# A change to a kernel

A Trainium2 kernel in Tile for eight cores. Each change is traced through the code before it is run; then its result is given, and at the end why.

## The inputs

From the reference program:

~~~python
kernel_name = 'mk_adaln_d1_jaxref_r4_e1bc7a'
_drawn_inputs = setup_float32
def setup_float32(seed: int=0):
    np.random.seed(seed)
    _w = jnp.asarray
    def _L0_attn_setup():
        import jax, jax.numpy as jnp
        import numpy as np
        B, S, HID = (4, 256, 256)
        H, D = (16, 64)
        NEG_INF = -10000000000.0
        def rope_alternate(inputs, position, min_timescale=1.0, max_timescale=10000.0):
            d = inputs.shape[-1]
            half = d // 2
            fraction = 2.0 * jnp.arange(half, dtype=jnp.float32) / d
            timescale = min_timescale * (max_timescale / min_timescale) ** fraction
            sinusoid = position[:, :, None, None] / timescale
            sin, cos = (jnp.sin(sinusoid), jnp.cos(sinusoid))
            first, second = jnp.split(inputs, 2, axis=-1)
            return jnp.concatenate([(first * cos - second * sin).astype(inputs.dtype), (second * cos + first * sin).astype(inputs.dtype)], axis=-1)
        key = jax.random.key(0)
        k1, k2, k3 = jax.random.split(key, 3)
        x = jax.random.normal(k1, (B, S, HID), dtype=jnp.float32)
        wqkv = jax.random.normal(k2, (HID, 3 * H * D), dtype=jnp.float32) * (1.0 / np.sqrt(HID))
        wo = jax.random.normal(k3, (H * D, HID), dtype=jnp.float32) * (1.0 / np.sqrt(H * D))
        return {'x': x, 'wqkv': wqkv, 'wo': wo}
    _L0_attn_in = _L0_attn_setup()
    def _L0_ffn_setup():
        import jax, jax.numpy as jnp
        import numpy as np
        NUM_EXPERTS = 8
        HIDDEN = 256
        FFN = 1024
        BATCH = 2
        SEQ = 512
        key = jax.random.key(0)
        k_x, k_g, k_u, k_d = jax.random.split(key, 4)
        scale_in = 1.0 / np.sqrt(HIDDEN)
        scale_mid = 1.0 / np.sqrt(FFN)
        return {'hidden_states': jax.random.normal(k_x, (BATCH, SEQ, HIDDEN), dtype=jnp.float32), 'Wg': jax.random.normal(k_g, (NUM_EXPERTS, HIDDEN, FFN), dtype=jnp.float32) * scale_in, 'Wu': jax.random.normal(k_u, (NUM_EXPERTS, HIDDEN, FFN), dtype=jnp.float32) * scale_in, 'Wd': jax.random.normal(k_d, (NUM_EXPERTS, FFN, HIDDEN), dtype=jnp.float32) * scale_mid}
    _L0_ffn_in = _L0_ffn_setup()
    _L0_c = _w((lambda *s: np.random.randn(*s).astype(np.float32) * 0.05)(8, 256))
    _L0_wmod = _w((lambda *s: np.random.randn(*s).astype(np.float32) * 0.05)(256, 6 * 256) * 256 ** (-0.5))
    _d = {'L0_attn_x': _L0_attn_in['x'], 'L0_attn_wqkv': _L0_attn_in['wqkv'], 'L0_attn_wo': _L0_attn_in['wo'], 'L0_ffn_Wg': _L0_ffn_in['Wg'], 'L0_ffn_Wu': _L0_ffn_in['Wu'], 'L0_ffn_Wd': _L0_ffn_in['Wd'], 'L0_c': _L0_c, 'L0_wmod': _L0_wmod}
    _x0 = _d['L0_attn_x']
    _d['L0_attn_x'] = jax.random.normal(jax.random.fold_in(jax.random.key(0), 1), (8, 512, 256), dtype=_x0.dtype)
    del _x0
    return _d
def setup_float32(seed=0):
    import zlib
    import numpy as np
    out = dict(_drawn_inputs(seed))
    spreads = {}
    factors = {}
    for name, (base, spread) in spreads.items():
        noise = np.random.default_rng([zlib.crc32(name.encode()), seed]).standard_normal(out[name].shape)
        drawn = base * np.exp(spread * noise) if base else spread * noise
        out[name] = jnp.asarray(drawn.astype(out[name].dtype))
    for name, factor in factors.items():
        out[name] = (out[name] * factor).astype(out[name].dtype)
    return out
def setup_inputs():
    return {k: jnp.asarray(v).astype(jnp.bfloat16) for k, v in setup_float32(0).items()}
~~~

## The kernel

This version passes the check below.

~~~python
import contextlib
import numpy as np
import ml_dtypes
import concourse.bass as bass
import concourse.tile as tile
from concourse import mybir
BF16 = mybir.dt.bfloat16
F32 = mybir.dt.float32
ALU = mybir.AluOpType
ACTF = mybir.ActivationFunctionType
P = 128
S = 512
NB = 4
HID = 256
KC = 2
H = 16
D = 64
FQ = H * D
E = 8
FFN = 1024
FT = FFN // P
EPS = 1e-5
def input_shard_spec():
    b = ("core_a", "core_b", "hbm")
    return {"L0_attn_x": (b, None, None), "L0_c": (b, None)}
def _rope_tables():
    half = D // 2
    fraction = 2.0 * np.arange(half, dtype=np.float64) / D
    timescale = 10000.0**fraction
    ang = np.arange(S, dtype=np.float64)[None, :] / timescale[:, None]
    cos, sin = np.cos(ang), np.sin(ang)
    ct = np.concatenate([cos] * 4, axis=0)
    st = np.concatenate([sin] * 4, axis=0)
    t = np.stack([ct, st, -st], axis=1).reshape(P, 3, 2, S // 2)
    return np.ascontiguousarray(t.transpose(0, 2, 1, 3)).reshape(P, 3 * S).astype(ml_dtypes.bfloat16)
class DstSplit:
    def __init__(self, parts):
        self.parts = parts
    def __getitem__(self, key):
        p, k, cols = key
        n = S // len(self.parts)
        a = cols.start // n
        return self.parts[a][p, k, cols.start - a * n : cols.stop - a * n]
def kernel(tc, ins, outs):
    nc = tc.nc
    x_d, wqkv_d, wo_d = ins["L0_attn_x"], ins["L0_attn_wqkv"], ins["L0_attn_wo"]
    wg_d, wu_d, wd_d = ins["L0_ffn_Wg"], ins["L0_ffn_Wu"], ins["L0_ffn_Wd"]
    c_d, wmod_d = ins["L0_c"], ins["L0_wmod"]
    out = outs[0]
    rope_d = nc.inline_tensor(_rope_tables(), name="rope_tables")
    with contextlib.ExitStack() as stack:
        stack.enter_context(tc.manual_schedule())
        cp = stack.enter_context(tc.sbuf_pool(name="const", bufs=1))
        ps = stack.enter_context(tc.psum_pool(name="ps", bufs=1))
        def bank(tag, shape, dtype, bufs=1):
            return ps.tile(shape, dtype, name=tag, tag=tag, bufs=bufs)
        x_sb = cp.tile([P, NB, HID], BF16, name="x_sb")
        c_sb = cp.tile([P, KC], BF16, name="c_sb")
        wmod_sb = cp.tile([P, KC, 6 * HID], BF16, name="wmod_sb", tag="W6")
        wqk_sb = cp.tile([P, KC, 2 * FQ], BF16, name="wqk_sb", tag="QK8")
        wv_sb = cp.tile([P, KC, FQ], BF16, name="wv_sb", tag="W4")
        rope_sb = cp.tile([P, 2, 3, S // 2], BF16, name="rope_sb")
        wo_sb = cp.tile([P, FT, HID], BF16, name="wo_sb")
        def load_x(eng, hb):
            eng.dma_start(out=x_sb[:, 2 * hb : 2 * hb + 2], in_=x_d[0, hb * 256 : (hb + 1) * 256].rearrange("(i p) d -> p i d", p=P))
        def load_wmod(eng, lo, hi):
            eng.dma_start(out=wmod_sb[:, :, lo:hi], in_=wmod_d[:, lo:hi].rearrange("(k p) f -> p k f", p=P))
        def load_wqkv(eng, lo, hi):
            dst = wqk_sb[:, :, lo:hi] if hi <= 2 * FQ else wv_sb[:, :, lo - 2 * FQ : hi - 2 * FQ]
            eng.dma_start(out=dst, in_=wqkv_d[:, lo:hi].rearrange("(k p) f -> p k f", p=P))
        def load_rope(a):
            nc.sync.dma_start(out=rope_sb[:, a], in_=rope_d[:, a * 3 * S // 2 : (a + 1) * 3 * S // 2].rearrange("p (t s) -> p t s", t=3))
        load_x(nc.sync, 0)
        nc.scalar.dma_start(out=c_sb[:], in_=c_d[0].rearrange("(k p) -> p k", p=P))
        load_wmod(nc.sync, 0, 512)
        load_wqkv(nc.sync, FQ, FQ + S)
        load_wqkv(nc.sync, 0, S)
        load_rope(0)
        load_x(nc.sync, 1)
        load_wqkv(nc.sync, FQ + S, 2 * FQ)
        load_wqkv(nc.sync, S, FQ)
        load_wqkv(nc.sync, 2 * FQ, 3 * FQ)
        load_wmod(nc.sync, 512, 1536)
        load_rope(1)
        nc.sync.dma_start(out=wo_sb[:], in_=wo_d.rearrange("(k p) f -> p k f", p=P))
        wg_sb = [cp.tile([P, KC, FFN], BF16, name=f"wg{e}") for e in range(E)]
        wu_sb = [cp.tile([P, KC, FFN], BF16, name=f"wu{e}") for e in range(E)]
        wd_sb = [cp.tile([P, FT, HID], BF16, name=f"wd{e}") for e in range(E)]
        def load_expert(e, what):
            dst, src = ((wg_sb, wg_d), (wu_sb, wu_d), (wd_sb, wd_d))[what]
            nc.sync.dma_start(out=dst[e][:], in_=src[e].rearrange("(k p) f -> p k f", p=P))
        for what in range(2):
            load_expert(0, what)
        wsrc = cp.tile([P, S], BF16, name="wsrc", tag="M1")
        def fill(tile_, n):
            for _ in range(n):
                nc.tensor.matmul(tile_[:], lhsT=wsrc[:, :P], rhs=wsrc[:, : tile_.shape[1]], start=True, stop=True)
        nc.vector.memset(wsrc[:], 0.0)
        ident = cp.tile([P, P], BF16, name="ident")
        nc.gpsimd.memset(ident[:], 0.0)
        nc.gpsimd.affine_select(out=ident[:], in_=ident[:], compare_op=ALU.not_equal, fill=1.0, base=0, pattern=[[-1, P]], channel_multiplier=1)
        mask = cp.tile([P, S], BF16, name="mask")
        nc.gpsimd.memset(mask[:], 0.0)
        nc.gpsimd.affine_select(out=mask[:, S - P : S], in_=mask[:, S - P : S], compare_op=ALU.is_ge, fill=-8e10, base=0, pattern=[[-1, P]], channel_multiplier=1)
        mhalf = cp.tile([P, NB], F32, name="mhalf")
        nc.gpsimd.memset(mhalf[:], -0.5)
        wk = stack.enter_context(tc.sbuf_pool(name="work", bufs=2))
        st = cp.tile([P, NB, 6], F32, name="st")
        mv = cp.tile([P, 2, NB, 2], F32, name="mv")
        rs = cp.tile([P, 2, NB], F32, name="rs")
        def layer_norm_T(src, blocks, dstT, which):
            layer_norm_stats(src, blocks, which)
            layer_norm_apply(src, blocks, dstT, which)
        def layer_norm_stats(src, blocks, which, later=False):
            b0, b1 = blocks[0], blocks[-1] + 1
            sbs = {b: wk.tile([P, 6], F32, name="bst", tag="bst") for b in blocks}
            for b in blocks:
                nc.vector.bn_stats(sbs[b][:], src[:, b, :])
            for b in blocks:
                nc.vector.bn_aggr(mv[:, which, b, :], sbs[b][:])
            nc.vector.tensor_scalar(rs[:, which, b0:b1], in0=mv[:, which, b0:b1, 1], scalar1=EPS, scalar2=None, op0=ALU.add)
            if later:
                return lambda: nc.gpsimd.tensor_tensor(rs[:, which, b0:b1], in0=rs[:, which, b0:b1], in1=mhalf[:, b0:b1], op=ALU.pow)
            nc.gpsimd.tensor_tensor(rs[:, which, b0:b1], in0=rs[:, which, b0:b1], in1=mhalf[:, b0:b1], op=ALU.pow)
        def layer_norm_xn(src, b, which):
            xn = wk.tile([P, HID], BF16, name="xn")
            nc.vector.tensor_scalar(xn[:], in0=src[:, b, :], scalar1=mv[:, which, b, 0:1], scalar2=rs[:, which, b : b + 1], op0=ALU.subtract, op1=ALU.mult)
            return xn
        def layer_norm_tr(xn, tag="mx", pad=0):
            if pad:
                fill(bank(tag, [P, S], F32, 2 if tag in "gu" else 1), pad)
            tp = bank(tag, [P, KC, P], BF16, 2 if tag in "gu" else 1)
            for k in range(KC):
                nc.tensor.transpose(tp[:, k, :], xn[:, k * P : (k + 1) * P], ident[:])
            return tp
        def layer_norm_x(src, b, which, tag="mx", pad=0):
            return layer_norm_tr(layer_norm_xn(src, b, which), tag, pad)
        def layer_norm_affine(tp, b, dstT, which, on_dve=False, split=False):
            for k in range(KC):
                if on_dve or (split and k == 1):
                    nc.vector.tensor_scalar(dstT[:, k, b * P : (b + 1) * P], in0=tp[:, k, :], scalar1=modT[which][:, 2 + k : 3 + k], scalar2=modT[which][:, k : k + 1], op0=ALU.mult, op1=ALU.add)
                    continue
                nc.scalar.activation(dstT[:, k, b * P : (b + 1) * P], tp[:, k, :], ACTF.Identity, scale=modT[which][:, 2 + k : 3 + k], bias=modT[which][:, k : k + 1])
        def layer_norm_apply(src, blocks, dstT, which, tag="mx"):
            for b in blocks:
                layer_norm_affine(layer_norm_x(src, b, which, tag), b, dstT, which)
        HS = S // 2
        qT = [cp.tile([P, H // 4, 2, HS], BF16, name=f"qT{a}", tag=f"qT{a}") for a in range(2)]
        kT = [cp.tile([P, H // 4, 2, HS], BF16, name=f"kT{a}") for a in range(2)]
        v_sb = [cp.tile([P, H, D + 1], BF16, name=f"v{b}", tag=f"v{b}") for b in range(NB)]
        for b in range(NB):
            nc.gpsimd.memset(v_sb[b][:, :, D : D + 1], 1.0)
        hT = [cp.tile([P, KC, HS], BF16, name=f"hT{a}") for a in range(2)]
        h2T = [cp.tile([P, KC, P], BF16, name=f"h2T{b}") for b in range(NB)]
        x1 = [cp.tile([P, HID], F32, name=f"x1{b}") for b in range(NB)]
        def qk_unit(a, which, tg, dve_add=False, tag="g"):
            dst, base = ((kT[a], FQ), (qT[a], 0))[which]
            A = bank(tag, [P, 2, HS], F32, 2)
            for s_ in range(2):
                c0 = base + (2 * tg + s_) * P
                for k in range(KC):
                    nc.tensor.matmul(A[:, s_, :], lhsT=wperm[:, k, c0 : c0 + P], rhs=hT[a][:, k, :], start=(k == 0), stop=(k == KC - 1))
            a_sb = wk.tile([P, 2, HS], BF16, name="a_sb", tag="hh", bufs=4)
            def evac():
                nc.scalar.copy(a_sb[:], A[:])
            def rope():
                t1 = wk.tile([P, 2, HS], BF16, name="t1", tag="s")
                t2 = wk.tile([P, 2, HS], BF16, name="t2", tag="u_sb")
                nc.vector.tensor_tensor(t1[:], in0=a_sb[:], in1=rope_sb[:, a, 0, :].unsqueeze(1).to_broadcast([P, 2, HS]), op=ALU.mult)
                nc.vector.tensor_tensor(t2[:], in0=a_sb[:], in1=rope_sb[:, a, 1:3, :], op=ALU.mult)
                (nc.vector if dve_add else nc.gpsimd).tensor_tensor(dst[:, tg, :, :], in0=t1[:], in1=t2[:, ::-1, :], op=ALU.add)
            return evac, rope
        def v_unit(b, hh, later=False, tag="g"):
            a = b // 2
            vp = bank(tag, [P, S], F32, 2)
            for k in range(KC):
                nc.tensor.matmul(vp[:], lhsT=hT[a][:, k, (b % 2) * P : (b % 2 + 1) * P], rhs=wv_sb[:, k, hh * S : (hh + 1) * S], start=(k == 0), stop=(k == KC - 1))
            def evac(eng=nc.scalar.copy):
                eng(v_sb[b][:, hh * 8 : (hh + 1) * 8, :D], vp[:].rearrange("p (h d) -> p h d", d=D))
            if later:
                return evac
            evac()
        by_head = {}
        def head_copy(name, src, lo, hi):
            if name not in by_head:
                if name == "q":
                    by_head[name] = cp.tile([P, H // 4, 2, HS], BF16, name="qR", tag="qT0")
                elif not by_head.get("kk"):
                    by_head["kk"] = cp.tile([P, 2, H // 4, 2, HS], BF16, name="kR", tag="QK8")
                    for a in range(2):
                        by_head[f"k{a}"] = by_head["kk"][:, a]
            dst = by_head[name]
            for j, s_ in order[lo:hi]:
                d0 = (j % 2) * 64 + s_ * 32
                (nc.sync.dma_start if name == "q" else nc.vector.tensor_copy)(out=dst[d0 : d0 + 32, :, j // 2, :], in_=src[j * 32 : j * 32 + 32, :, s_, :])
        order = [(j, s_) for j in range(4) for s_ in range(2)]
        GH = 4
        pads = {(0, 1): 1, (0, 3): 1}
        class Attn:
            def __init__(self, i, wide, late=99):
                self.i, self.W = i, (i + 1) * P
                self.done = 0
                self.wide, self.late = wide, late
                self.nmax = wk.tile([P, H], F32, name="nmax")
                self.rc = wk.tile([P, H], F32, name="rc")
                self.cx = wk.tile([P, H, D], BF16, name="cx", bufs=1)
                self.lgs, self.mls, self.pTs, self.cps, self.ctps = {}, {}, {}, {}, {}
            def mx(self, shape, dtype):
                return bank("acc" if self.wide and shape[1] == GH else "mx", shape, dtype)
            def lg(self, p):
                i, W = self.i, self.W
                if i == 0 and p in (1, 3):
                    banks = [bank(t, [P, S], F32) for t in ("mx", "acc")]
                elif i == 0 and p % 2:
                    banks = [bank("u", [P, S], F32, 2) for _ in range(2)]
                else:
                    banks = [bank(f"lg{o}", [P, S], F32) for o in range(2)]
                fill(banks[0], pads.get((i, p), 0))
                tg, j0 = p // 2, (p % 2) * 2
                if i >= 2:
                    for half in range(2):
                        c0, c1 = half * HS, min(W, (half + 1) * HS)
                        for o in range(2):
                            r0 = o * 64
                            nc.tensor.matmul(banks[o][:, c0:c1], lhsT=by_head["q"][r0 : r0 + 64, tg, p % 2, (i % 2) * P : (i % 2 + 1) * P], rhs=by_head[f"k{half}"][r0 : r0 + 64, tg, p % 2, : c1 - c0], start=True, stop=True, tile_position=(r0, 0))
                    self.lgs[p] = banks
                    return
                for half in range((i + 2) // 2):
                    c0, c1 = half * HS, min(W, (half + 1) * HS)
                    for s_ in range(2):
                        for o in range(2):
                            r0 = (j0 + o) * 32
                            nc.tensor.matmul(banks[o][:, c0:c1], lhsT=qT[i // 2][r0 : r0 + 32, tg, s_, (i % 2) * P : (i % 2 + 1) * P], rhs=kT[half][r0 : r0 + 32, tg, s_, : c1 - c0], start=(s_ == 0), stop=(s_ == 1), tile_position=(r0, 0))
                self.lgs[p] = banks
            def ttr(self, p):
                W = self.W
                if self.wide:
                    pair = wk.tile([P, 2, HS], F32, name="mlp", tag="ml")
                    tiles = [pair[:, o, :] for o in range(2)]
                else:
                    tiles = [wk.tile([P, S], F32, name="ml", tag="ml") for o in range(2)]
                for o, lg in enumerate(self.lgs.pop(p)):
                    h = 2 * p + o
                    nc.vector.tensor_tensor_reduce(out=tiles[o][:, :W], in0=lg[:, :W], in1=mask[:, S - W : S], scale=-0.125, scalar=3.0e38, op0=ALU.add, op1=ALU.min, accum_out=self.nmax[:, h : h + 1])
                    self.mls[h] = tiles[o]
            def ptr(self, g):
                tp = bank("u", [P, GH, P], BF16, 2)
                for j in range(GH):
                    nc.tensor.transpose(tp[:, j, :], self.prall[:, g * GH + j, :], ident[:])
                pT = wk.tile([P, GH, P], BF16, name="pT", tag="pT")
                nc.scalar.copy(pT[:], tp[:])
                self.pTs[g] = pT
            def ex(self, p, no_dma=False):
                i, W = self.i, self.W
                if p % 2 == 0:
                    if i > 0:
                        self.pr = wk.tile([P, GH, W], BF16, name="pr", tag="pr")
                    else:
                        if p == 0:
                            self.prall = wk.tile([P, H, W], BF16, name="prall", tag="pr")
                        self.pr = self.prall[:, 2 * p : 2 * p + GH, :]
                for o in range(2):
                    h = 2 * p + o
                    nc.scalar.activation(self.pr[:, h % GH, :], self.mls.pop(h)[:, :W], ACTF.Exp, scale=-1.0, bias=self.nmax[:, h : h + 1])
                if no_dma:
                    next_load(self, p)
                elif p % 2:
                    pT = wk.tile([P, GH * (i + 1), P], BF16, name="pT", tag="t" if self.i == 0 and p % 4 == 1 else "pT")
                    nc.sync.dma_start_transpose(pT[:], self.pr[:, :, :].rearrange("p g w -> p (g w)"))
                    next_load(self, p)
                    self.pTs[p // 2] = pT
            def pv(self, g, tag=None):
                i, pT = self.i, self.pTs.pop(g)
                cps = bank(tag, [P, GH, D + 1], F32, 2 if tag in "gu" else 1) if tag else self.mx([P, GH, D + 1], F32)
                for j in range(GH):
                    h = g * GH + j
                    for kb in range(i + 1):
                        nc.tensor.matmul(cps[:, j, :], lhsT=pT[:, j * (i + 1) + kb, :], rhs=v_sb[kb][:, h, :], start=(kb == 0), stop=(kb == i))
                self.cps[g] = cps
            def cxn(self, g):
                cps = self.cps.pop(g)
                sl = slice(g * GH, (g + 1) * GH)
                nc.vector.reciprocal(self.rc[:, sl], cps[:, :, D])
                nc.vector.tensor_tensor(self.cx[:, sl, :], in0=cps[:, :, :D], in1=self.rc[:, sl].unsqueeze(2).to_broadcast([P, GH, D]), op=ALU.mult)
            def ctp(self, g):
                cxf = self.cx[:].rearrange("p h d -> p (h d)")
                if self.wide and g == 3:
                    ctp = bank("acc", [P, 2, P], BF16)
                elif self.wide:
                    if g == 0:
                        self.ctall = bank("mx", [P, FT, P], BF16)
                    ctp = self.ctall[:, 2 * g : 2 * g + 2, :]
                else:
                    ctp = self.mx([P, 2, P], BF16)
                if g == 0:
                    self.cxT = wk.tile([P, FT, P], BF16, name="cxT", bufs=1)
                for k in range(2):
                    nc.tensor.transpose(ctp[:, k, :], cxf[:, (2 * g + k) * P : (2 * g + k + 1) * P], ident[:])
                self.ctps[g] = ctp
            def ctd(self, g):
                if g == 0:
                    self.cxT = wk.tile([P, FT, P], BF16, name="cxT", bufs=1)
                nc.sync.dma_start_transpose(self.cxT[:, 2 * g : 2 * g + 2, :], self.cx[:, g * GH : (g + 1) * GH, :].rearrange("p h d -> p (h d)"))
            def cte(self, g):
                nc.scalar.copy(self.cxT[:, 2 * g : 2 * g + 2], self.ctps.pop(g)[:, :2, :])
            def wo(self, ks=range(FT)):
                if self.done == 0:
                    self.wop = bank("u", [P, HID], F32, 2) if self.wide else bank("mx", [P, HID], F32)
                for k in ks:
                    nc.tensor.matmul(self.wop[:], lhsT=self.cxT[:, k, :], rhs=wo_sb[:, k, :], start=(self.done == 0), stop=(self.done == FT - 1))
                    self.done += 1
            def res(self):
                i, wop = self.i, self.wop
                tmp = wk.tile([P, HID], F32, name="tmp1", tag="tmp", bufs=1)
                nc.vector.tensor_tensor(tmp[:], in0=wop[:], in1=gates[:, 0, :], op=ALU.mult)
                nc.vector.scalar_tensor_tensor(x1[i][:], in0=tmp[:], scalar=4.0, in1=x_sb[:, i, :], op0=ALU.mult, op1=ALU.add)
                layer_norm_stats(X1(), [i], 1)
        class X1:
            def __getitem__(self, key):
                return x1[key[1]][:, :]
        LAG = 2
        class Ffn:
            def __init__(self, units):
                self.units = units
                self.hh, self.acc = {}, {}
                self.seen = {}
            def up(self, n):
                blk, e, f = self.units[n]
                g = bank("g", [P, 4, P], F32, 2)
                u = bank("u", [P, 4, P], F32, 2)
                for dstp, w in ((g, wg_sb[e]), (u, wu_sb[e])):
                    for j in range(4):
                        for k in range(KC):
                            nc.tensor.matmul(dstp[:, j, :], lhsT=w[:, k, (f + j) * P : (f + j + 1) * P], rhs=h2T[blk][:, k, :], start=(k == 0), stop=(k == KC - 1))
                self.g, self.u = g, u
                self.t = wk.tile([P, 4, P], F32, name="t")
                nc.scalar.activation(self.t[:], g[:], ACTF.Tanh, scale=0.5)
            def last(self, n):
                blk, e, f = self.units[n]
                gs = [bank("g", [P, 2, P], F32, 2), bank("lg1", [P, 2, P], F32)]
                us = [bank("u", [P, 2, P], F32, 2), bank("mx", [P, 2, P], F32)]
                for dsts, w in ((gs, wg_sb[e]), (us, wu_sb[e])):
                    for j in range(4):
                        for k in range(KC):
                            nc.tensor.matmul(dsts[j // 2][:, j % 2, :], lhsT=w[:, k, (f + j) * P : (f + j + 1) * P], rhs=h2T[blk][:, k, :], start=(k == 0), stop=(k == KC - 1))
                ts = [wk.tile([P, 2, P], F32, name="t_half", tag="t") for _ in range(2)]
                ss = [wk.tile([P, 2, P], BF16, name="s_half", tag="s") for _ in range(2)]
                hh = wk.tile([P, 4, P], BF16, name="hh", bufs=4)
                for h in range(2):
                    nc.scalar.activation(ts[h][:], gs[h][:], ACTF.Tanh, scale=0.5)
                for h in range(2):
                    nc.vector.scalar_tensor_tensor(ss[h][:], in0=ts[h][:], scalar=1.0, in1=gs[h][:], op0=ALU.add, op1=ALU.mult)
                for h in range(2):
                    nc.vector.tensor_tensor(hh[:, 2 * h : 2 * h + 2, :], in0=ss[h][:], in1=us[h][:], op=ALU.mult)
                self.hh[n] = hh
            def residual(self, b):
                rg = wk.tile([P, HID], F32, name="rg", tag="ml")
                y = wk.tile([P, HID], F32, name="y", tag="ml")
                hl = [wk.tile([P, HID], BF16, name=f"hl{q}", tag="xn") for q in range(2)]
                def mm():
                    for q in range(2):
                        nc.tensor.matmul(self.acc[b][:, b % 2, :], lhsT=ident[:], rhs=hl[q][:], start=False, stop=False, skip_group_check=True)
                return (
                    lambda: nc.vector.reciprocal(rg[:], gates[:, 1, :]),
                    lambda: nc.vector.scalar_tensor_tensor(y[:], in0=x1[b][:], scalar=0.5, in1=rg[:], op0=ALU.mult, op1=ALU.mult),
                    lambda: nc.vector.tensor_copy(hl[0][:], y[:]),
                    lambda: nc.vector.tensor_tensor(hl[1][:], in0=y[:], in1=hl[0][:], op=ALU.subtract),
                    mm,
                )
            def gate(self, n, mode):
                s = wk.tile([P, 4, P], BF16, name="s")
                hh = wk.tile([P, 4, P], BF16, name="hh", bufs=4)
                if mode != "psum":
                    u_sb = wk.tile([P, 4, P], BF16, name="u_sb")
                    nc.scalar.copy(u_sb[:], self.u[:])
                nc.vector.scalar_tensor_tensor(s[:], in0=self.t[:], scalar=1.0, in1=self.g[:], op0=ALU.add, op1=ALU.mult)
                if mode != "psum":
                    (nc.gpsimd if mode == "pool" else nc.vector).tensor_tensor(hh[:], in0=s[:], in1=u_sb[:], op=ALU.mult)
                else:
                    nc.vector.tensor_tensor(hh[:], in0=s[:], in1=self.u[:], op=ALU.mult)
                self.hh[n] = hh
            def down(self, n):
                if n < 0:
                    return
                blk, e, f = self.units[n]
                hh = self.hh.pop(n)
                a = (0, 0, 2, 3)[blk]
                first = a not in self.acc
                if first:
                    self.acc[a] = bank(("acc", None, "lg0", "acc")[a], [P, 2, HID], F32)
                self.seen[blk] = self.seen.get(blk, 0) + 1
                for j in range(4):
                    nc.tensor.matmul(self.acc[a][:, blk % 2, :], lhsT=hh[:, j, :], rhs=wd_sb[e][:, f + j, :], start=(first and j == 0), stop=(self.seen[blk] == 2 * E and j == 3), skip_group_check=True)
        mines = {}
        def finish_direct(acc, b):
            a = b // 2
            nc.vector.scalar_tensor_tensor(mines[a][:, b % 2, :], in0=acc[:, b % 2, :], scalar=2.0, in1=gates[:, 1, :], op0=ALU.mult, op1=ALU.mult)
        def finish_evac(acc, b, add):
            a = b // 2
            if a not in mines:
                mines[a] = cp.tile([P, 2, HID], BF16, name=f"mine{a}", tag=f"M{a}")
            tmp = wk.tile([P, HID], F32, name="tmp2", tag="tmp", bufs=1)
            nc.vector.scalar_tensor_tensor(tmp[:], in0=acc[:, b % 2, :], scalar=2.0, in1=gates[:, 1, :], op0=ALU.mult, op1=ALU.mult)
            add.tensor_tensor(mines[a][:, b % 2, :], in0=tmp[:], in1=x1[b][:], op=ALU.add)
        def finish_last(b, tag):
            mine = mines[b // 2][:, b % 2, :]
            every = cp.tile([P, 8, HID], BF16, name="every_last", tag=tag)
            with tc.collective(replica_groups=[list(range(8))], shared_outs=[every[:]], sems=2) as cc:
                parts = [slice(h * 64, (h + 1) * 64) for h in range(2)]
                incs = [cc.remote_dma_broadcast_einops(every[sl], mine[sl], remote_sem=cc.sems[h], repeat="R p f -> S p R f") for h, sl in enumerate(parts)]
                for h, sl in enumerate(parts):
                    cc.wait_inc(cc.sems[h], incs[h], acquire=[every[sl]])
            for h, sl in enumerate(parts):
                (nc.scalar if h else nc.sync).dma_start(out=out[:, b * P + h * 64 : b * P + (h + 1) * 64].rearrange("r p d -> p r d"), in_=every[sl])
        def finish_blocks(blocks, tag, last=False):
            nb = len(blocks)
            c0 = blocks[0] % 2
            mine = mines[blocks[0] // 2][:, c0 : c0 + nb, :]
            every = cp.tile([P, 8, nb * HID], BF16, name=f"every{blocks[0]}", tag=tag)
            with tc.collective(replica_groups=[list(range(8))], shared_outs=[every[:]], sems=1) as cc:
                (recv,) = cc.sems
                inc = cc.remote_dma_broadcast_einops(every[:], mine.rearrange("p b d -> p (b d)"), remote_sem=recv, repeat="R p f -> S p R f")
                cc.wait_inc(recv, inc, acquire=[every[:]])
            r0 = blocks[0] * P
            for q in range(2):
                for b in range(nb):
                    (nc.scalar if last and q else nc.sync).dma_start(out=out[q * 4 : q * 4 + 4, r0 + b * P : r0 + (b + 1) * P].rearrange("r p d -> p r d"), in_=every[:, q * 4 : q * 4 + 4, b * HID : (b + 1) * HID])
        warm = bank("acc", [P, S], F32)
        def warm_up(n, warm=warm):
            warm = warm or bank("g", [P, S], F32, 2)
            for _ in range(n):
                nc.tensor.matmul(warm[:], lhsT=wsrc[:, :P], rhs=wsrc[:], start=True, stop=True)
        warm_up(8)
        layer_norm_stats(x_sb, [0, 1], 0)
        sc = cp.tile([P, KC], BF16, name="sc")
        scb = cp.tile([P, 2, KC, P], BF16, name="scb", tag="M0")
        modT = [cp.tile([P, 4], F32, name=f"modT{j}") for j in range(2)]
        gates = cp.tile([P, 2, HID], F32, name="gates")
        if True:
            th = wk.tile([P, KC], F32, name="th", bufs=1)
            nc.scalar.activation(th[:], c_sb[:], ACTF.Tanh, scale=0.5)
            tw = wk.tile([P, KC], F32, name="tw", bufs=1)
            nc.vector.scalar_tensor_tensor(tw[:], in0=th[:], scalar=1.0, in1=c_sb[:], op0=ALU.add, op1=ALU.mult)
            nc.vector.tensor_scalar(sc[:], in0=tw[:], scalar1=0.5, scalar2=None, op0=ALU.mult)
            lo = wk.tile([P, KC], F32, name="lo", bufs=1)
            nc.vector.scalar_tensor_tensor(lo[:], in0=tw[:], scalar=0.5, in1=sc[:], op0=ALU.mult, op1=ALU.subtract)
            nc.vector.tensor_copy(scb[:, 0], sc[:].unsqueeze(2).to_broadcast([P, KC, P]))
            nc.vector.tensor_copy(scb[:, 1], lo[:].unsqueeze(2).to_broadcast([P, KC, P]))
        def mod_columns(j0, vecs, tag="mx"):
            mp = bank(tag, [P, 4], F32, 2 if tag in "gu" else 1)
            for j, vec in enumerate(vecs):
                for hh in range(KC):
                    for k in range(KC):
                        nc.tensor.matmul(mp[:, 2 * j + hh : 2 * j + hh + 1], lhsT=wmod_sb[:, k, vec * HID + hh * P : vec * HID + hh * P + P], rhs=sc[:, k : k + 1], start=(k == 0), stop=(k == KC - 1))
            m = modT[j0 // 4]
            nc.vector.tensor_copy(m[:, 0:2], mp[:, 0:2])
            nc.vector.tensor_scalar(m[:, 2:4], in0=mp[:, 2:4], scalar1=1.0, scalar2=None, op0=ALU.add)
        mod_columns(0, (0, 1))
        warm_up(2)
        tps = [layer_norm_x(x_sb, b, 0, f"lg{b}") for b in range(2)]
        warm_up(4)
        wperm = cp.tile([P, KC, 2 * FQ], BF16, name="wperm", tag="W8")
        def build_wperm(base, hf, eng):
            c0 = base + hf * S
            for k in range(KC):
                src = wqk_sb[:, k, c0 : c0 + S].rearrange("p (g j s c) -> p s g j c", g=2, j=4, s=2)
                dst = wperm[:, k, c0 : c0 + S].rearrange("p (g s j c) -> p s g j c", g=2, s=2, j=4)
                for s_ in range(2):
                    eng.tensor_copy(dst[:, s_], src[:, s_])
        def gate_mm(j, later=False):
            vec = (2, 5)[j]
            gp = bank("g", [P, HID], F32, 2)
            for q in range(2):
                for k in range(KC):
                    nc.tensor.matmul(gp[:], lhsT=scb[:, q, k, :], rhs=wmod_sb[:, k, vec * HID : (vec + 1) * HID], start=(q == 0 and k == 0), stop=(q == 1 and k == KC - 1))
            if later:
                return lambda: nc.scalar.copy(gates[:, j, :], gp[:])
            nc.scalar.copy(gates[:, j, :], gp[:])
        def gate_fix(j):
            g_ = gates[:, j, :]
            sg = wk.tile([P, HID], F32, name="sg", tag="tmp", bufs=1)
            nc.gpsimd.tensor_scalar(sg[:], in0=g_, scalar1=0.0, scalar2=0.5, op0=ALU.is_ge, op1=ALU.subtract)
            nc.gpsimd.tensor_tensor(g_, in0=sg[:], in1=g_, op=ALU.mult)
            nc.gpsimd.tensor_scalar(g_, in0=g_, scalar1=0.125, scalar2=None, op0=ALU.max)
            nc.gpsimd.tensor_tensor(g_, in0=g_, in1=sg[:], op=ALU.mult)
        loads = [(0, 2)] + [(e, w) for e in range(1, E) for w in range(3)]
        def slot_load():
            load_expert(*loads.pop(0))
        def next_load(at, p):
            n = 1 if at.i == 1 else 6 if at.i == 0 and p == 7 else 1 if at.i == 0 and p == 1 else 0
            for _ in range(n):
                if loads:
                    load_expert(*loads.pop(0))
        build_wperm(FQ, 0, nc.vector)
        build_wperm(0, 0, nc.gpsimd)
        build_wperm(FQ, 1, nc.gpsimd)
        for b in range(2):
            layer_norm_affine(tps[b], b, DstSplit(hT), 0, b == 1)
        K, Q = 0, 1
        pend = []
        def unit(a, which, tg, dve_add=False, tag="g"):
            evac, rope = qk_unit(a, which, tg, dve_add, tag)
            evac()
            pend.append(rope)
        def flush(n=1):
            for _ in range(n):
                if pend:
                    pend.pop(0)()
        at0, at1 = Attn(0, True), Attn(1, True, 4)
        ats = [(at0, p) for p in range(8)] + [(at1, p) for p in range(8)]
        def lg_idx(n):
            if n < 16:
                ats[n][0].lg(ats[n][1])
        unit(0, K, 0, True)
        unit(0, Q, 0, True, "u")
        layer_norm_stats(x_sb, [2, 3], 0)
        build_wperm(0, 1, nc.gpsimd)
        flush()
        unit(0, K, 1)
        flush()
        unit(0, Q, 1, False, "u")
        nm = wk.tile([P, 2], F32, name="nm", bufs=1)
        nc.vector.scalar_tensor_tensor(nm[:], in0=mv[:, 0, 2:4, 0], scalar=-1.0, in1=rs[:, 0, 2:4], op0=ALU.mult, op1=ALU.mult)
        def xn_dma(b):
            xb = wk.tile([P, HID], BF16, name="xn")
            nc.scalar.activation(xb[:], x_sb[:, b, :], ACTF.Identity, scale=rs[:, 0, b : b + 1], bias=nm[:, b - 2 : b - 1])
            nc.sync.dma_start_transpose(h2T[b][:], xb[:])
        fill(bank("mx", [P, S], F32), 4)
        v_unit(0, 0)
        xn_dma(3)
        lg_idx(0)
        flush()
        unit(0, K, 2)
        xn_dma(2)
        lg_idx(1)
        flush()
        unit(0, Q, 2, False, "u")
        at0.ttr(0)
        at0.ex(0)
        flush()
        unit(0, K, 3)
        at0.ttr(1)
        at0.ex(1)
        flush()
        lg_idx(2)
        unit(0, Q, 3, True, "u")
        lg_idx(3)
        at0.ttr(2)
        at0.ex(2)
        flush()
        v_unit(0, 1)
        ga = gate_mm(0, True)
        at0.ttr(3)
        ga()
        at0.ex(3)
        flush()
        lg_idx(4)
        lg_idx(5)
        v01 = v_unit(1, 0, True)
        at0.ttr(4)
        at0.ex(4)
        lg_idx(6)
        at0.ttr(5)
        at0.ex(5)
        lg_idx(7)
        at0.ttr(6)
        at0.pv(0)
        at0.ex(6)
        at0.ttr(7)
        at0.ex(7, True)
        v01()
        gate_fix(0)
        for b in (2, 3):
            for k in range(KC):
                nc.gpsimd.tensor_scalar(hT[1][:, k, (b - 2) * P : (b - 1) * P], in0=h2T[b][:, k, :], scalar1=modT[0][:, 2 + k : 3 + k], scalar2=modT[0][:, k : k + 1], op0=ALU.mult, op1=ALU.add)
        v10 = v_unit(1, 1, True)
        at0.cxn(0)
        lg_idx(8)
        at0.ptr(3)
        at1.ttr(0)
        at0.pv(1, "u")
        at0.ctp(0)
        at0.cxn(1)
        at0.cte(0)
        v10()
        at0.pv(3)
        at0.cxn(3)
        at0.pv(2, "u")
        at0.ctp(1)
        at0.cxn(2)
        at0.cte(1)
        at0.ctp(3)
        at0.cte(3)
        at0.wo(range(4))
        at0.ctp(2)
        at0.cte(2)
        at0.wo((6, 7))
        k0, k0_rope = qk_unit(1, K, 0)
        k0()
        at0.wo((4, 5))
        at1.ex(0)
        lg_idx(9)
        at0.res()
        mod_columns(4, (3, 4), "mx")
        k0_rope()
        unit(1, Q, 0, False, "u")
        v_unit(3, 0)
        unit(1, K, 1)
        unit(1, Q, 1, False, "u")
        v20 = v_unit(2, 0, True)
        xn0 = layer_norm_xn(X1(), 0, 1)
        tps0 = [bank(t, [P, P], BF16) for t in ("mx", "acc")]
        for k in range(KC):
            nc.tensor.transpose(tps0[k][:], xn0[:, k * P : (k + 1) * P], ident[:])
        nc.scalar.activation(h2T[0][:, 0, :], tps0[0][:], ACTF.Identity, scale=modT[1][:, 2:3], bias=modT[1][:, 0:1])
        nc.vector.tensor_scalar(h2T[0][:, 1, :], in0=tps0[1][:], scalar1=modT[1][:, 3:4], scalar2=modT[1][:, 1:2], op0=ALU.mult, op1=ALU.add)
        at1.ttr(1)
        v20()
        v_unit(2, 1, False, "u")
        flush(1)
        at0.wide = at1.wide = False
        at2, at3 = Attn(2, False), Attn(3, False)
        FS = [0, 4]
        units = [(b, e, f) for b in range(NB) for e in range(E) for f in FS]
        ffn = Ffn(units)
        NP = len(units)
        frontE, frontA, frontD, back, backL, backD, backT = {}, {}, {}, {}, {}, {}, {}
        def at_slot(d, n, *fns):
            d.setdefault(n, []).extend(fns)
        def pair(at, p, n):
            at_slot(backL, n, lambda: at.lg(p))
            at_slot(backT, n, lambda: at.ttr(p))
            at_slot(frontA, n + 1, lambda: at.ex(p))
        mx_used = set()
        def mx_slot(n):
            while n in mx_used:
                n += 1
            mx_used.add(n)
            return n
        def fin(at, g, n):
            n = mx_slot(n)
            at_slot(back, n, lambda: at.pv(g))
            at_slot(backD, n, lambda: at.cxn(g))
            if at.i > 1:
                at_slot(frontA, n + 1, lambda: at.ctd(g))
                return n + 2
            return fin2(at, g, n + (2 if at.i == 3 else 1))
        def fin2(at, g, n):
            n = mx_slot(n)
            at_slot(back, n, lambda: at.ctp(g))
            at_slot(frontE, n + 1, lambda: at.cte(g))
            return n + 1
        def ln_stage(i, n):
            st_ = {}
            at_slot(backD, n, lambda: st_.update(xn=layer_norm_xn(X1(), i, 1)))
            n = mx_slot(n + (2 if i == 3 else 1))
            at_slot(back, n, lambda: st_.update(tp=layer_norm_tr(st_["xn"])))
            at_slot(frontE, n + 1, lambda: layer_norm_affine(st_["tp"], i, DstSplit(h2T), 1))
        def close(at, i, n):
            n = mx_slot(n)
            at_slot(back, n, at.wo)
            at_slot(frontD, n + 1, at.res)
            ln_stage(i, n + 1)
        def qk(which, tg, n):
            d = {}
            at_slot(back, n, lambda: d.update(f=qk_unit(1, which, tg, False, "gu"[which])))
            at_slot(frontE, n + 1, lambda: d["f"][0]())
            at_slot(backT, n + 1, lambda: d["f"][1]())
        def vu(b, hh, n):
            d = {}
            at_slot(back, n, lambda: d.update(f=v_unit(b, hh, True, "gu"[hh])))
            at_slot(frontE, n + 1, lambda: d["f"]())
        for n in range(11):
            at_slot(frontA, n, slot_load)
        for p in range(2, 8):
            pair(at1, p, p - 2)
        fin(at1, 0, 3)
        fin(at1, 1, 5)
        fin(at1, 2, 8)
        close(at1, 1, fin(at1, 3, 10))
        s2 = [16, 17, 18, 19, 20, 21, 22, 23]
        s3 = [24, 25, 26, 27, 29, 30, 32, 33]
        def copies(name, src, plan):
            lo = 0
            for n, m in plan:
                at_slot(backT, n, lambda lo=lo, m=m: head_copy(name, src, lo, lo + m))
                lo += m
        copies("k0", kT[0], ((4, 1), (5, 1), (6, 1), (7, 1), (8, 1), (9, 1), (10, 2)))
        copies("k1", kT[1], ((11, 2), (12, 2), (14, 2), (15, 2)))
        copies("q", qT[1], ((13, 4), (14, 4)))
        at_slot(frontA, 0, lambda: at1.ex(1))
        for n in range(1, 4):
            at_slot(frontD, n, flush)
        for m, n in enumerate((5, 7, 8, 9)):
            qk(m % 2, 2 + m // 2, n)
        vu(3, 1, 13)
        for at, sl in ((at2, s2), (at3, s3)):
            for p in range(8):
                pair(at, p, sl[p])
            for g in range(4):
                n = fin(at, g, sl[2 * g + 1] + at.i + 1)
            close(at, at.i, n)
        at_slot(back, 36, lambda: gate_mm(1), lambda: gate_fix(1))
        at_slot(frontD, 44, lambda: finish_evac(ffn.acc[0], 0, nc.gpsimd))
        at_slot(frontD, 45, lambda: finish_evac(ffn.acc[0], 1, nc.gpsimd))
        at_slot(back, 46, lambda: finish_blocks([0, 1], "W8"))
        *steps, fold = ffn.residual(3)
        for n, fn in enumerate(steps):
            at_slot(backD, 54 + n, fn)
        at_slot(back, 60, fold)
        at_slot(frontD, 51, lambda: finish_evac(ffn.acc[2], 2, nc.gpsimd))
        at_slot(back, 52, lambda: finish_blocks([2], "W6"))
        for n in range(NP):
            for fn in frontE.pop(n, []):
                fn()
            if n < NP - 1:
                ffn.up(n)
            else:
                ffn.last(n)
            for fn in frontA.pop(n, []):
                fn()
            for fn in frontD.pop(n, []):
                fn()
            if n < NP - 1:
                ffn.gate(n, "dve" if n >= 36 else "psum" if n > 7 and n % 4 == 3 else "pool")
            ffn.down(n - LAG)
            for d in (back, backL, backD, backT):
                for fn in d.pop(n, []):
                    fn()
        assert not back and not backL and not backD and not backT and not frontE and not frontA and not frontD and not back
        for n in range(NP - LAG, NP):
            ffn.down(n)
        finish_direct(ffn.acc[3], 3)
        finish_last(3, "W4")
~~~

## The check

Each version is built for the chip and then run in the instruction-level simulator with its race detector on. The run must end, and the outputs must be finite and agree with the reference within bounds. A version can fail by a data race, a semaphore race, a deadlock, NaN or inf, wrong values, a read of memory that it has not written, or a refusal by the build. The simulator fills memory that was never written with NaN and refuses most reads of bytes that still belong to an earlier tile. Tile gives a tile its slot at its first write; tiles of one tag take their slots in the order in which the code first writes them, while other ready work may be reordered; a deadlock over slots is found when the kernel is built.

## Change 1, to the kernel above

~~~diff
--- before.py
+++ after.py
@@ -686,7 +686,7 @@
                 at_slot(backT, n, lambda lo=lo, m=m: head_copy(name, src, lo, lo + m))
                 lo += m
         copies("k0", kT[0], ((4, 1), (5, 1), (6, 1), (7, 1), (8, 1), (9, 1), (10, 2)))
-        copies("k1", kT[1], ((11, 2), (12, 2), (14, 2), (15, 2)))
+        copies("k1", kT[1], ((12, 2), (13, 2), (15, 2), (16, 2)))
         copies("q", qT[1], ((13, 4), (14, 4)))
         at_slot(frontA, 0, lambda: at1.ex(1))
         for n in range(1, 4):
~~~

### Trace

1. The diff has one hunk. The plan of `copies("k1", kT[1], ...)` goes from slots 11, 12, 14, 15 to slots 12, 13, 15, 16, with two copies in each. It touches the source `kT[1]`, the destination `by_head["k1"]` (half 1 of the `kR` tile, tag QK8), the Vector queue through `tensor_copy`, and the `backT` lists of slots 11 to 16. No shape, pool tag, semaphore or PSUM bank is altered.

2. Which bytes does each slot write? `order` is (0,0),(0,1),(1,0),(1,1),(2,0),(2,1),(3,0),(3,1), and `d0 = (j % 2) * 64 + s_ * 32` with destination `dst[d0 : d0 + 32, :, j // 2, :]`.
   - Slot 12 (lo 0, hi 2, j=0): partitions 0-63, index 0.
   - Slot 13 (2 to 4, j=1): partitions 64-127, index 0.
   - Slot 15 (4 to 6, j=2): partitions 0-63, index 1.
   - Slot 16 (6 to 8, j=3): partitions 64-127, index 1.

   The counts sum to 8, so all of half 1 is written, with all four `tg` at once.

3. Does a reader come before its writer? The first reader is `at2.lg(0)`, since `s2[0]` is 16 and `pair` puts it in `backL` of slot 16. The loop runs `for d in (back, backL, backD, backT)`, so that read is emitted before slot 16's copies. `lg` for i=2 has W=384; half 1 has c0=256, c1=384 and reads `by_head["k1"][r0 : r0 + 64, tg, p % 2, :128]`. With p=0 that is tg 0, index 0, r0 0 and 64. Index 0 was written at slots 12 and 13. The late copies at slot 16 write index 1 only, so the read does not need them.

4. `at2.lg(1)` sits in `backL` of slot 17, with p % 2 = 1. It reads index 1 on both partition halves, written at slots 15 and 16. Slot 16's `backT` precedes slot 17, so program order puts the write first and Tile draws the read-after-write wait from Vector to TensorE. Later p from 2 to 7 use slots 18 to 23, and `at3` starts at 24. The margin is one slot, but it is sufficient.

5. Could slot 16 form a cycle? `copies` is called before the `at2` pairs are registered, so within `backT` of slot 16 the Vector order is two copies, then `at2.ttr(0)`. The copies may at most wait for `lg(0)` if overlap were judged coarsely over the interleaved index. `lg(0)` waits for slot 12 and 13 copies, for the half-0 copies (slots 4 to 10), for the `q` DMAs of slot 13, and for the `lg0`/`lg1` banks, last read by `at1.ttr(7)` at slot 5. None of these waits for the slot 16 copies. The graph stays acyclic.

6. Is the source complete and still held? The K units for a=1 are tg 0 and 1 in the prologue, tg 2 at slot 5 and tg 3 at slot 8 (m=0 and m=2). Their ropes run in `backT` at slots 6 and 9; prologue ropes are flushed before the loop or by slots 1 to 3. The last write of `kT[1]` is the GpSimd add of slot 9, before slot 12. Each `kT` tile has a tag no other tile uses, so nothing displaces it by slot 16.

7. Destination slot: `by_head["kk"]` is created by the k0 copy at slot 4, which also sets `k1`, so `head_copy("k1", ...)` allocates nothing. Its slot came from `wqk_sb`, whose readers in `build_wperm` are all emitted in the prologue. No later tile uses QK8.

8. Neighbours on Vector: slot 13 also holds at1's `res` and `layer_norm_xn`; the copies follow the latter. at1's `wo` is in slot 12, its transposes in 14 and the affine in `frontE` of 15, so `h2T[1]` is ready for block 1's first `up(16)`. The copies take no pool slot. The Trainium skill's VectorE page makes the hang condition start from an instruction with two SBUF tensor inputs in different quadrants; a copy has one input, so it is never that instruction, and the nearby two-input operations start at partition 0 on both sides.

9. The closing `assert` needs empty lists; slots 12 to 16 are all popped, since NP is 64.

10. Weighing: no fault was found. The riskiest new access is `at2.lg(0)` at slot 16 ahead of the last copies, closed by `dst[d0 : d0 + 32, :, j // 2, :]`, which for j=3 writes index 1 while p=0 reads index 0. The forecast is that the version passes.

Verdict before the run: it passes the check (chance of passing: 95 in 100).

### Result

The version passed the check.

## Why change 1 passed

A near version read memory that it had not written, or went out of bounds:

~~~text
concourse.bass_interp.WorkerFailure: Worker process crashed during simulation: 1 (exit code 1), 2 (exit code 1), 3 (exit code 1), 4 (exit code 1), 5 (exit code 1), 6 (exit code 1), 7 (exit code 1), 8 (exit code 1)
Worker 1 raised RuntimeError: Attempt to read data for sbuf tensor kR_938 (id: 188) accessed memory that's potentially conflicting with
- wqk_sb_105 (line 60, id: 9)
(The other workers' errors are in this exception's `raised`, and on stderr.)
~~~

From that version to this one:

~~~diff
--- before.py
+++ after.py
@@ -687,5 +687,5 @@
                 lo += m
         copies("k0", kT[0], ((4, 1), (5, 1), (6, 1), (7, 1), (8, 1), (9, 1), (10, 2)))
-        copies("k1", kT[1], ((11, 2), (12, 2), (16, 2), (17, 2)))
+        copies("k1", kT[1], ((12, 2), (13, 2), (15, 2), (16, 2)))
         copies("q", qT[1], ((13, 4), (14, 4)))
         at_slot(frontA, 0, lambda: at1.ex(1))
~~~

The easiest place to break is the first reader of index 1 of `by_head["k1"]`. `at2.lg(1)` stands in `backL` of slot 17 (`s2` holds 16, 17, ...) and, with `p % 2` equal to 1, reads `by_head[f"k{half}"][r0 : r0 + 64, tg, p % 2, : c1 - c0]` at r0 0 and 64. The line `copies("k1", kT[1], ((12, 2), (13, 2), (15, 2), (16, 2)))` writes index 1 in slots 15 (j=2, partitions 0-63) and 16 (j=3, partitions 64-127), so both precede that read. `at2.lg(0)` in slot 16 reads only index 0, written in slots 12 and 13.

The near version had `(16, 2), (17, 2)`. The loop `for d in (back, backL, backD, backT)` runs slot 17's `backL` before its `backT`, so `at2.lg(1)` was issued before the j=3 copies. Partitions 64-127 of index 1 then still held bytes of `wqk_sb`, which shares tag QK8 with `kR`; the message names exactly that pair. The message names no reader, but the code leaves only `at2.lg(1)`: nothing except `lg` of `at2` and `at3` reads `kR`, `at2.lg(0)` reads index 0, which was filled by slot 12, and every later `lg` comes after slot 17's copies. The deciding rule is from the code, with the simulator's refusal of an earlier tile's bytes from the message: Tile orders a read after the writes issued before it, and a copy issued later supplies nothing.

On a chip. No chip run of this version is shown, and a pass in the simulator leaves that open.

The trace in hindsight. The forecast was right. Steps 3 and 4 decided it, by separating index 0 from index 1 and setting `backT` of slot 16 against `backL` of slot 17; the near version's message supports that one-slot margin.

Step 5's "last read by `at1.ttr(7)` at slot 5" holds for slot 16: `pair(at1, p, p - 2)` puts p=7 in slot 5, and the down accumulator `bank(("acc", None, "lg0", "acc")[a], ...)` takes the tag `lg0` only for block 2, later.

The result settles the doubt of step 5 about a cycle through slot 16, and the early-read doubt of step 4 in the simulator.

To carry over. When copies that fill a tile piece by piece are moved to later slots, map each piece to its partitions and index and compare its slot, and its list's place within the slot, with the first read of that piece.
